# A change to a kernel

A Trainium2 kernel in raw Bass. Each change is traced through the code before it is run; then its result is given, and at the end why.

## The inputs

From the reference program:

~~~python
kernel_name = 'mk_gnn_resnorm_d4_gnn_r16_a645b5'
~~~

The reference program's inputs, by name, type and shape:

~~~text
x: float32 [3125, 64]
src: int32 [100000]
dst: int32 [100000]
edge_attr_4: float32 [100000, 4]
edge_type_9: int32 [100000]
node_vec: float32 [3125]
L0_gnn_Wq: float32 [64, 64]
L0_gnn_bq: float32 [64]
L0_gnn_Wk: float32 [64, 64]
L0_gnn_bk: float32 [64]
L0_gnn_Wv: float32 [64, 64]
L0_gnn_bv: float32 [64]
L0_gnn_Wo: float32 [64, 64]
L0_gnn_bo: float32 [64]
L0_gnn_Wf: float32 [64, 64]
L0_gnn_bf: float32 [64]
L0_gnn_gamma: float32 [64]
L0_gnn_beta: float32 [64]
L1_gnn_W: float32 [64, 64]
L1_gnn_We: float32 [3, 64]
L1_gnn_be: float32 [64]
L1_gnn_Wpre: float32 [192, 64]
L1_gnn_bpre: float32 [64]
L1_gnn_Wpost: float32 [832, 64]
L1_gnn_bpost: float32 [64]
L1_gnn_Wih: float32 [64, 192]
L1_gnn_bih: float32 [192]
L1_gnn_Whh: float32 [64, 192]
L1_gnn_bhh: float32 [192]
L2_gnn_W1a: float32 [64, 128]
L2_gnn_b1a: float32 [128]
L2_gnn_W1b: float32 [128, 128]
L2_gnn_b1b: float32 [128]
L2_gnn_W2a: float32 [128, 128]
L2_gnn_b2a: float32 [128]
L2_gnn_W2b: float32 [128, 128]
L2_gnn_b2b: float32 [128]
L2_gnn_Wlin: float32 [128, 64]
L2_gnn_blin: float32 [64]
L3_gnn_weights: float32 [3, 18, 64, 64]
L3_gnn_biases: float32 [3, 18, 64]
~~~

## The kernel

This version passes the check below. Parts that the changes do not touch are left out, as marked.

~~~python
from contextlib import ExitStack, nullcontext
import concourse.bass as bass
from concourse import mybir
F32 = mybir.dt.float32
BF16 = mybir.dt.bfloat16
I32 = mybir.dt.int32
I16 = mybir.dt.int16
U8 = mybir.dt.uint8
ALU = mybir.AluOpType
ACT = mybir.ActivationFunctionType
X_AXIS = mybir.AxisListType.X
P = 128
N, E, C, R = 3125, 100000, 64, 9
NB = 25
NP = NB * P
NV = N // NB
HEADS, HD = 4, 16
SLOTS = 16
REC = 6
EP, EW = 80, 1250
ROW = 125
NROW = E // ROW
NSTAGE = 2
# ... lines 24 to 31 stand in the diff
KV = 2 * C + 3
# ... lines 33 to 38 left out
def build(nc, a, out):
    dram = lambda name, shape, dt=F32: nc.dram_tensor(name, shape, dt, kind="Internal").ap()
# ... lines 41 to 43 left out
    sorted_dst = dram("sorted_dst", [E, 1], I32)
    sorted_rec = dram("sorted_rec", [E, REC], I32)
    tmin_tab = dram("tmin_tab", [NROW], I16)
# ... lines 47 to 52 stand in the diff
    x2_tab = dram("x2_tab", [NP, C])
    h1_tab = dram("h1_tab", [NP, 2 * C])
    cnt_tab = dram("cnt_tab", [NP, R])
    with ExitStack() as ctx:
        sb = lambda name, shape, dt=F32: ctx.enter_context(nc.sbuf_tensor(name, shape, dt))
        sem = lambda name: ctx.enter_context(nc.semaphore(name))
        arena = sb("arena", [P, 26600])
        def at(off, parts, *shape, dt=F32):
            n = 1
            for s in shape:
                n *= s
            v = arena[0:parts, off:off + n]
            if dt != F32:
                v = v.bitcast(dt)
            if len(shape) == 2:
                v = v.rearrange("p (a b) -> p a b", b=shape[1])
            if len(shape) == 3:
                v = v.rearrange("p (a b c) -> p a b c", b=shape[1], c=shape[2])
            return v
# ... lines 72 to 87 left out
        G = [at(0, P, SLOTS, KV), at(GBUF, P, SLOTS, KV)]
# ... lines 89 to 91 left out
        weighted = [at(6208, P, SLOTS, C + HEADS), at(21754, P, SLOTS, C + HEADS)]
        ownR = at(7296, P, NB, 3 * C)
        accV = at(12100, P, NB, C + HEADS)
# ... lines 95 to 102 stand in the diff
        accS = at(17300, P, NB, 2 * C)
# ... lines 104 to 123 left out
        T1 = sb("T1", [P, NP])
        T2 = sb("T2", [P, NP])
# ... lines 126 to 138 left out
        codes = sb("codes", [P, NB, 3])
        identB = sb("identB", [P, P], BF16)
# ... lines 141 to 153 left out
        oh_lo = sb("oh_lo", [ROW, 2, 4, P], BF16)
        oh_hi = sb("oh_hi", [ROW, 2, 4, NB * R], BF16)
# ... lines 156 to 162 stand in the diff
        slotI = sb("slotI", [P, SLOTS], I32)
# ... lines 164 to 172 left out
        reach = sb("reach", [P, BINS + 1])
# ... lines 174 to 178 left out
        smallI = sb("smallI", [P, 6, NB], I32)
        infoR = sb("infoR", [P, NB, 3], I32)
        bcast = sb("bcast", [NB, 2, P])
        cum = sb("cum", [P, 3, NB])
# ... lines 183 to 188 left out
        totI = sb("totI", [P, 3], I32)
        totF = sb("totF", [P, 2])
        nv = sb("nv", [P, NB])
        lsum = sb("lsum", [P, 2])
        ones = sb("ones", [P, P])
# ... lines 194 to 214 left out
        tp = ctx.enter_context(nc.psum_tensor("tp", [P, 2, 512], F32))
        mm = ctx.enter_context(nc.psum_tensor("mm", [P, 2, 512], F32))
        l3 = ctx.enter_context(nc.psum_tensor("l3", [P, 3, 512], F32))
        hist = ctx.enter_context(nc.psum_tensor("hist", [P, 512], F32))
# ... lines 219 to 221 left out
        w_in = sem("w_in")
# ... lines 223 to 258 stand in the diff
        attrsT_full, attrsT_ready, edge_terms = (sem(n) for n in ("attrsT_full", "attrsT_ready", "edge_terms"))
        lin_ready, lin_out = sem("lin_ready"), [sem(f"lin_out{u}") for u in range(2)]
        index_in, index_used = [sem(f"index_in{u}") for u in range(2)], sem("index_used")
        attrs_in = [sem(f"attrs_in{u}") for u in range(2)]
        h_ready, sq_ready, sums_full, hmax_ready, hmin_ready, sums_used = (
            sem(n) for n in ("h_ready", "sq_ready", "sums_full", "hmax_ready", "hmin_ready", "sums_used"))
# ... lines 265 to 296 left out
        recC = at(20330, EP, REC, dt=I32)
        unsorted = sb("unsorted", [P, 1], I32)
# ... lines 299 to 310 stand in the diff
        SI = lambda k: smallI[:, k, :]
# ... lines 312 to 316 left out
        def _(sp):
            dma = sp.dma_start
            row = lambda v: v.rearrange("(a n) -> a n", a=1)
            dma(dst_sb, a["dst"].rearrange("(p n) -> p n", p=EP)).then_inc(edges_in, 16)
            dst_rows = a["dst"].rearrange("(p n) -> p n", p=EP)
            dma(dst_next[0:EP - 1], dst_rows[1:, 0:1], allow_slow_non_contiguous=True).then_inc(edges_in, 16)
            dma(dst_next[EP - 1:], dst_rows[EP - 1:, EW - 1:]).then_inc(edges_in, 16)
# ... lines 324 to 331 left out
            with sp.If(flag > 0):
# ... lines 333 to 340 left out
                dma(rec_sb, sorted_rec.rearrange("(p n) c -> p n c", p=EP)).then_inc(resorted, 16)
            sp.wait_ge(dst_final, 1)
            dma(dst_tab.rearrange("(p n) -> p n", p=EP), dst_sb).then_inc(dst_out, 16)
            sp.wait_ge(tmin_cast, 1)
            dma(tmin_tab.rearrange("(p n) -> p n", p=EP), tmin_small).then_inc(tmin_out, 16)
            sp.wait_ge(tmin_out, 16)
            dma(tminB, row(tmin_tab).to_broadcast([P, NROW])).then_inc(tmin_in, 16)
            sp.wait_ge(rec_built, 1)
            dma(rec_tab[0:E, :].rearrange("(p n) c -> p n c", p=EP), rec_sb).then_inc(rec_out, 16)
            dma(rec_tab[E:, :].rearrange("(a n) c -> a (n c)", a=1), zrow[:].bitcast(I32)).then_inc(rec_out, 16)
            kv_rows = kv_tab.rearrange("(p b) c -> p b c", b=NB)
            for k, pair in enumerate(PAIRS):
# ... lines 353 to 364 stand in the diff
            sp.wait_ge(info_out, 16 * NB)
            own_rows = own_tab.rearrange("(p b) c -> p b c", b=NB)
            dma(infoR[:].bitcast(F32), own_rows[:, :, 3 * C:]).then_inc(info_in, 16)
# ... lines 368 to 374 stand in the diff
                dma(b_rows[:, pair[0]:pair[-1] + 1], sR[:, pair[0]:pair[-1] + 1]).then_inc(b_out, 16)
            def lin_rows(i, u):
                return lin_tab[u][bass.ds(i, 1)].rearrange("a p n -> (a p) n")
            def load_index(i, u):
                dma(lin[u][:, 0], lin_rows(i, u)[:, 0:SLOTS]).then_inc(index_in[u], 16)
            def load_attrs(i, u):
                dma(lin[u][:, 1:].rearrange("p k s -> p (k s)"), lin_rows(i, u)[:, SLOTS:]).then_inc(attrs_in[u], 16)
            pairs = sp.value_load(totI[0:1, 0:1], min_val=HI + 1, max_val=STEPS // 2 - 8)
            for u in range(2):
                sp.wait_ge(lin_out[u], 16 * (pairs + 1))
# ... lines 385 to 401 stand in the diff
                    if s >= 5:
                        sp.wait_ge(conv_full, s - 4)
                    dma(atL[s % 5], at_tab[s % NB]).then_inc(at_in[s % 5], 16)
        @block.gpsimd
        def _(pool):
# ... lines 407 to 455 left out
            for b in range(NB):
                pool.wait_ge(row_index, b // 5 + 1)
                gather(dstrow[:, b], dst_rows, SI(0)[:, b:b + 1]).then_inc(row_in[b // 5], 16)
# ... lines 459 to 461 left out
            pool.affine_select(out=Wslots[:], in_=Wslots[:], compare_op=ALU.is_ge, fill=0.0, base=0,
                               pattern=[[-3, SLOTS], [0, C]], channel_multiplier=1)
# ... lines 464 to 470 stand in the diff
                pool.wait_ge(stage_out[k], 16 * len(PAIRS[k::NSTAGE]))
            pool.wait_ge(rec_out, 32)
            def gather_loop(L, buf, table):
                pairs = pool.value_load(totI[0:1, 0:1], min_val=HI + 1, max_val=STEPS // 2 - 8)
# ... lines 475 to 494 left out
            pool.wait_ge(steps_in, 16)
            pool.wait_ge(codes_out, 16)
            gather_loop(LOOP0, G, kv_tab)
            pool.wait_ge(b_out, 16 * len(PAIRS))
            pairs = pool.value_load(totI[0:1, 0:1], min_val=HI + 1, max_val=STEPS // 2 - 8)
            with pool.Fori(0, pairs) as i:
                for u in range(2):
# ... lines 502 to 505 left out
                    pool.sem_inc(pool_steps, 1)
# ... lines 507 to 513 stand in the diff
                    scatter(x2_tab, infoR[:, b, 0:1], xN[:, b]).then_inc(x2_out, 16)
# ... lines 515 to 531 left out
        def _(pe):
# ... lines 533 to 561 left out
            with pe.If(flag > 0):
                with pe.Fori(0, EW) as i:
                    pe.wait_ge(column_ready, i + 1)
                    pe.matmul(l3[:, 2, 0:P], colF.to_broadcast([P, P]), ident[:], start=True, stop=True).then_inc(
# ... lines 566 to 575 left out
            pe.wait_ge(we_spread, 1)
# ... lines 577 to 611 stand in the diff
            pe.wait_ge(steps_in, 16)
# ... lines 613 to 615 left out
            pe.drain().then_inc(weighted_sums, 1)
            pe.drain().then_inc(at_full, 1)
            pairs = pe.value_load(totI[0:1, 0:1], min_val=HI + 1, max_val=STEPS // 2 - 8)
            with pe.Fori(0, pairs) as i:
                for u in range(2):
# ... lines 621 to 624 left out
                    with pe.If(new > 0):
                        pe.wait_ge(a_copied, finished(word))
# ... lines 627 to 631 left out
                    for s in range(SLOTS):
                        last = pe.matmul(wsum[u], ident[:], weighted[u][:, s], start=(s == 0), stop=(s == SLOTS - 1))
                    last.then_inc(weighted_sums, 1)
                    with pe.If(new > 0):
                        transpose_counts(finished(word))
            pe.wait_ge(ohA_ready, 2 * pairs + 1)
# ... lines 638 to 650 stand in the diff
            pe.wait_ge(mm_evac, ring["mm"])
# ... lines 652 to 654 left out
            def step1(i, u, with_hist):
                pe.wait_ge(attrs_in[u], 16 * (i + 1))
                pe.matmul(tp[0:3 * SLOTS, u, 0:P], eam[u].rearrange("p s k -> p (s k)"), ident[:],
                          start=True, stop=True).then_inc(attrsT_full, 1)
                pe.wait_ge(attrsT_ready, 2 * i + u + 1)
                pe.wait_ge(h_ready, 2 * i + u + 1)
                for j in range(2):
                    last = pe.matmul(mm[:, j, :], eaT[u], Wslots[:, 8 * j:8 * j + 8].rearrange("p s c -> p (s c)"),
                                     start=True, stop=True)
                last.then_inc(edge_terms, 1)
                for q in range(4 if with_hist else 0):
                    pe.wait_ge(hist_oh, 8 * i + 4 * u + q + 2)
                    for j in range(4):
                        last = pe.matmul(hist[:, 0:NB * R], oh_lo[:, q % 2, j], oh_hi[:, q % 2, j],
                                         start=False, stop=True, skip_group_check=True)
                    last.then_inc(hist_mm, 1)
                pe.wait_ge(sq_ready, 2 * i + u + 1)
                pe.wait_ge(sums_used, 2 * i + u + 1)
                for s in range(SLOTS):
                    last = pe.matmul(l3[:, u, 0:2 * C + R], ident[:], hh[u][:, s], start=(s == 0), stop=(s == SLOTS - 1))
                last.then_inc(sums_full, 1)
            pe.wait_ge(mm_evac, ring["mm"])
# ... lines 677 to 679 left out
            pe.matmul(l3[:, 1, 0:2 * C + R], zerosb[:, 0:P], zerosb[:, 0:2 * C + R], start=True, stop=True).then_inc(
                sums_full, 1)
            pairs = pe.value_load(totI[0:1, 0:1], min_val=HI + 1, max_val=STEPS // 2 - 8)
            with pe.Fori(0, HI) as i:
                for u in range(2):
                    step1(i, u, True)
# ... lines 686 to 692 stand in the diff
            pe.wait_ge(tp_evac, ring["tp"])
            for g in GROUPS:
# ... lines 695 to 701 stand in the diff
                for j, b in enumerate(pair):
# ... lines 703 to 708 left out
            def mlp(Wa, Wb, src, rows):
# ... lines 710 to 716 left out
                pe.wait_ge(mm_evac, ring["mm"])
            def conv(c, parts):
                pe.wait_ge(mm_evac, ring["mm"])
                pe.wait_ge(parts_ready, c + 1)
                w = parts.shape[2] * parts.shape[3]
                with pe.Fori(0, 5) as i:
                    for k in range(5):
                        pe.wait_ge(at_in[k], 16 * (i + 5 * c + 1))
                        pe.wait_ge(conv_evac, 5 * i + (k + 25 * c + 1))
                        for t in range(NB):
                            last = pe.matmul(conv_banks[k][:, 0:w], atL[k][:, cols(t)],
# ... lines 728 to 734 stand in the diff
            pe.wait_ge(z_done, 1)
# ... lines 736 to 740 left out
# ... lines 741 to 747 stand in the diff
                    pe.wait_ge(l3_used, b - 1)
                    pe.wait_ge(l3_usedA, b - 1)
                for j in range(3):
                    last = pe.matmul(rel_banks[b % 2][j][:, 0:6 * C], T1[0:C + 1, cols(b)],
                                     Wrel[:, 6 * j:6 * j + 6].rearrange("k r n -> k (r n)"), start=True, stop=True)
                last.then_inc(l3_full, 1)
        @block.scalar
        def _(act):
# ... lines 756 to 803 left out
            copy_all(T1, C)
# ... lines 805 to 822 stand in the diff
            pairs = act.value_load(totI[0:1, 0:1], min_val=HI + 1, max_val=STEPS // 2 - 8)
            with act.Fori(0, pairs) as i:
                for u in range(2):
# ... lines 826 to 837 left out
                    for j in range(0, 4, 2):
# ... lines 839 to 841 left out
                        for k in range(2):
                            last = act.activation(onehotA[:, j + k], distance[k], ACT.Relu,
# ... lines 844 to 847 left out
                    last.then_inc(ohA_ready, 1)
                    with act.If(new > 0):
                        copy_tiles(finished(word))
            act.wait_ge(ohA_summed, 2 * pairs + 1)
# ... lines 852 to 859 left out
# ... lines 860 to 867 stand in the diff
                        act.activation(rel_off[:, r], relation[u], ACT.Abs, bias=negrel[:, r:r + 1])
                    act.drain()
# ... lines 870 to 873 left out
                    for dst, bias, ready in ((hmax[u], neg[u], hmax_ready), (hmin[u], pos[u], hmin_ready)):
# ... lines 875 to 880 stand in the diff
# ... lines 881 to 917 left out
        def _(dve):
# ... lines 919 to 1036 left out
            for pair in PAIRS:
# ... lines 1038 to 1043 left out
                bank = mm[:, k % 2].rearrange("p (b c) -> p b c", c=4 * C)[:, 0:n]
# ... lines 1045 to 1048 left out
            dve.wait_ge(mm_full, ring["mm"] + 1)
            dve.tensor_copy(edgeB[:].rearrange("p a c -> p (a c)"), mm[:, ring["mm"] % 2, 0:4 * C])
            dve.tensor_copy(Wslots[:], bm(mm[0:3 * SLOTS, ring["mm"] % 2, 5 * C:6 * C], SLOTS)).then_inc(w_spread, 1)
            ts(lsum[:, 1:2], mm[:, ring["mm"] % 2, 4 * C:4 * C + 1], 1.0 / N, None, op0=ALU.mult).then_inc(mm_evac, 1)
# ... lines 1053 to 1055 left out
            for g in range(0, NB, 5):
                dve.wait_ge(row_in[g // 5], 16 * 5)
                tt(cmp_row[:, g:g + 5], dstrow[:, g:g + 5], bc(nodeF[:, g:g + 5], ROW), ALU.is_lt)
# ... lines 1059 to 1070 stand in the diff
            tt(S(END_), S(START_), S(DEG_), ALU.add)
            d()
            tt(at_least, bc(S(BIN_), BINS + 1), bm(binF[:], NB), ALU.is_ge)
            d()
# ... lines 1075 to 1081 stand in the diff
            tt(pairsN, pairsN, earlier, ALU.mult)
            infoN = ownN[:, :, 3 * C:].bitcast(I32)
            dve.tensor_copy(infoN[:, :, 0], nodeI[:])
            dve.tensor_copy(infoN[:, :, 1], S(START_))
# ... lines 1086 to 1092 stand in the diff
            d()
# ... lines 1094 to 1121 stand in the diff
            d()
            ts(SI(5)[0:NB, 0:1], S(MAXD_)[0:NB, 0:1], float(SLOTS - 1), None, op0=ALU.add)
# ... lines 1124 to 1126 left out
            dve.tensor_copy(S(NIT_)[0:NB, 0:1], SI(5)[0:NB, 1:2])
# ... lines 1128 to 1138 stand in the diff
            d()
            tt(slotOK[:], slotOK[:], bc(cum[:, 2], SLOTS), ALU.is_lt)
# ... lines 1141 to 1152 left out
            tt(fval[:, 1, 0:NB - 1], fval[:, 0, 1:NB], fval[:, 0, 0:NB - 1], ALU.subtract)
# ... lines 1154 to 1160 stand in the diff
            tt(ind3, bc(gF[:], NB), bm(cum[:, 0], SP_), ALU.is_ge)
            ts(totI[:, 0:1], totI[:, 1:2], 1, None, op0=ALU.logical_shift_right)
# ... lines 1163 to 1179 left out
            ts(tabF[:, 1], tabF[:, 1], 0.0, float(SLOTS), op0=ALU.max, op1=ALU.min)
# ... lines 1181 to 1187 stand in the diff
            dve.wait_ge(hist_in, 32)
# ... lines 1189 to 1339 left out
            zp = small[:, ZP_:ZP_ + 4, :].rearrange("p a b -> p (a b)").rearrange("p (b h) -> p b h", h=HEADS)
            ts(zp, accV[:, :, C:], 1.0, None, op0=ALU.add)
            d()
# ... lines 1343 to 1349 stand in the diff
            for g in GROUPS:
# ... lines 1351 to 1362 left out
            d()
# ... lines 1364 to 1370 stand in the diff
            for pair in PAIRS:
                k = ring["mm"]
# ... lines 1373 to 1376 left out
                dve.tensor_copy(sR[:, s], v[:, :, C:2 * C]).then_inc(ab_done, 1)
# ... lines 1378 to 1384 left out
            dve.memset(hmin[1], BIG)
# ... lines 1386 to 1391 stand in the diff
                blk = block_in(before)
                row_of = lambda acc: acc[:, bass.ds(blk, 1), :]
# ... lines 1394 to 1397 left out
                tt(v_, v_, l3[:, u:u + 1, 2 * C:2 * C + R], ALU.add).then_inc(sums_used, 1)
                dve.wait_ge(hmax_ready, g + 1)
                red_(red[:, 0:C], hmax[u].rearrange("p s c -> p c s"), X_AXIS, ALU.max)
                dve.wait_ge(hmin_ready, g + 1)
# ... lines 1402 to 1407 left out
            def step1(i, u, with_hist):
                blk = block_in(word[u])
                h = hh[u][:, :, 0:C]
                wait_rows(LOOP1, u)
                tt(h, G1[u], aR[:, bass.ds(blk, 1), :].to_broadcast([P, SLOTS, C]), ALU.add).then_inc(index_used, 1)
                dve.wait_ge(attrs_in[u], 16 * (i + 1))
                prepare_step(2 * i + u + 1, 1 - u)
                d().then_inc(LOOP1.free, 1)
                tt(h, h, bc(ewm[u], C), ALU.mult)
                d()
                dve.wait_ge(edge_terms, 2 * i + u + 1)
                tt(h, h, mm[:].rearrange("p a (s c) -> p (a s) c", c=C), ALU.add).then_inc(h_ready, 1)
                for q in range(4 if with_hist else 0):
                    dve.wait_ge(hist_mm, 8 * i + 4 * u + q + 1)
                    for j in range(4):
                        t = bass.ds(16 * (2 * i + u) + 4 * q + j, 1)
# ... lines 1424 to 1429 stand in the diff
                for u in range(2):
                    step1(i, u, True)
            with dve.Fori(HI, pairs) as i:
                for u in range(2):
# ... lines 1434 to 1439 stand in the diff
            ts(S(LOGD_), S(DEGR_), 1.0, None, op0=ALU.max)
# ... lines 1441 to 1455 left out
                tt(agg[:, :, dst], src, bm(rowsB[:, 2], NB), ALU.add)
# ... lines 1457 to 1463 stand in the diff
                s = slice(g[0], g[-1] + 1)
                v = mm[:, k % 2].rearrange("p (b c) -> p b c", c=2 * C)[:, 0:len(g)]
                tt(mpR[:, s], mpR[:, s], v[:, :, 0:C], ALU.add)
                tt(sR[:, s], v[:, :, C:2 * C], bc(S(RATIO_)[:, s], C), ALU.mult).then_inc(mm_evac, 1)
# ... lines 1468 to 1474 stand in the diff
            ask(d())
# ... lines 1476 to 1488 left out
            d()
# ... lines 1490 to 1496 stand in the diff
                dve.memset(acc, 0.0)
                begin_loop(L)
                pairs = dve.value_load(totI[0:1, 0:1], min_val=HI + 1, max_val=STEPS // 2 - 8)
# ... lines 1500 to 1555 left out
            tt(sR, sR, bm(rowsB[:, 3], NB), ALU.add)
# ... lines 1557 to 1563 stand in the diff
            cnts = cntR.rearrange("p b a r -> p b (a r)")
            red_(S(CNTT_), cnts, X_AXIS, ALU.add)
# ... lines 1566 to 1569 left out
            for lo, hi, b in ((lo, hi, b) for lo, hi in PARTS for b in range(lo, hi)):
                dve.wait_ge(l3_full, b + 1)
                for j in range(2):
                    last = tt(prodL3[b % 2][:, 6 * C * j:6 * C * (j + 1)].rearrange("p (r c) -> p r c", c=C),
# ... lines 1574 to 1609 left out
~~~

## The check

Each version is built for the chip and then run in the instruction-level simulator with its race detector on. The run must end, and the outputs must be finite and agree with the reference within bounds. A version can fail by a data race, a semaphore race, a deadlock, NaN or inf, wrong values, a read of memory that it has not written, or a refusal by the build. The simulator fills memory that was never written with NaN and refuses most reads of bytes that still belong to an earlier tile.

## Change 1, to the kernel above

~~~diff
--- before.py
+++ after.py
@@ -24,8 +24,8 @@
 STEPS = 6400
 SP_ = STEPS // P
 HI = 25
-GT = 9
-GW = GT * P
+GW = 512
+DIGITS = (0, 3, 8, 11, 16, 19, 22)
 BINS = 64
 BIG = 1.0e30
 EPS = 1e-5
@@ -47,6 +47,7 @@
     step_tab = dram("step_tab", [STEPS], I16)
     kv_tab = dram("kv_tab", [NP, KV])
     at_tab = dram("at_tab", [NB, P, NP], BF16)
+    at_pack = dram("at_pack", [NB, P, GW], I32)
     own_tab = dram("own_tab", [NP, OWN])
     b_tab = dram("b_tab", [NP, C])
     lin_tab = [dram(f"lin_tab{u}", [STEPS // 2, P, LREC]) for u in range(2)]
@@ -95,8 +96,9 @@
         onehotA = at(19450, P, 4 * GW // 2, dt=BF16).rearrange("p (s c) -> p s c", s=4)
         onehot = at(13800, P, 4 * GW, dt=BF16).rearrange("p (r s c) -> p r s c", r=2, s=4)
         colI = at(18408, P, GW // 2, dt=I16)
-        atS = at(23450, P, NP // 2, dt=BF16)
-        packed = at(25050, P, GW, dt=I32)
+        atS = at(23450, P, GW, dt=I32)
+        packed = at(25050, P, GW)
+        place = at(26190, P, NB, len(DIGITS))
         hsrc = at(19450, ROW, NROW, dt=I32)
         accMx = at(14100, P, NB, C)
         accMn = at(15700, P, NB, C)
@@ -156,7 +158,8 @@
         part = sb("hist_part", [ROW, NROW])[:]
         code = sb("hist_code", [ROW, NROW])[:]
         htyp = at(22650, ROW, NROW, dt=I32)
-        zerosb = sb("zerosb", [P, GW // 3], BF16)
+        zerosb = sb("zerosb", [P, GW], BF16)
+        edge_sums = sb("edge_sums", [P, 3, NB])
         ident = sb("ident", [P, P])
         nodeI = sb("nodeI", [P, NB], I32)
         nodeF = sb("nodeF", [P, NB])
@@ -223,36 +226,38 @@
         tmin_cast, tmin_out, tmin_in = sem("tmin_cast"), sem("tmin_out"), sem("tmin_in")
         rec_built, rec_out = sem("rec_built"), sem("rec_out")
         row_index, row_in = sem("row_index"), [sem(f"row_in{k}") for k in range(5)]
-        start_done, ends_shifted = sem("start_done"), sem("ends_shifted")
-        bins_ready, bins_summed, rank_done = sem("bins_ready"), sem("bins_summed"), sem("rank_done")
+        plan_done, STARTS, BINNED, RANKS, CODES, MAXIMA, ROUNDS, WORDS = sem("plan_done"), 1, 2, 3, 4, 5, 6, 7
+        plan_sums, ENDS, BINS_OVER, MAXIMA_T, ROUNDS_OVER = sem("plan_sums"), 1, 2, 3, 4
         info_out, info_in = sem("info_out"), sem("info_in")
-        deg_done, degT_full, nit_done, cum_full = sem("deg_done"), sem("degT_full"), sem("nit_done"), sem("cum_full")
-        steps_done, steps_out, steps_in = sem("steps_done"), sem("steps_out"), sem("steps_in")
+        steps_out, steps_in = sem("steps_out"), sem("steps_in")
         tp_full, tp_evac = sem("tp_full"), sem("tp_evac")
         mm_full, mm_evac = sem("mm_full"), sem("mm_evac")
         act_q, act_r = sem("act_q"), sem("act_r")
         stage_out = [sem(f"stage_out{k}") for k in range(NSTAGE)]
         stage_ready, we_spread = sem("stage_ready"), sem("we_spread")
         own_in = sem("own_in")
-        x1_done, x2_done, wv_done, ab_done, agg_done, out_done = (
-            sem(n) for n in ("x1_done", "x2_done", "wv_done", "ab_done", "agg_done", "out_done"))
+        x_done, X1, X2, X3 = sem("x_done"), 1, 2, 3
+        sums_done, WV, AGG, OUT = sem("sums_done"), 1, 2, 3
+        ab_done = sem("ab_done")
         b_out, x2_out, h1_out = sem("b_out"), sem("x2_out"), sem("h1_out")
         z_done = sem("z_done")
         edge_full = sem("edge_full")
         hist_in, hist_oh, hist_mm, hist_done, hist_out = (
             sem(n) for n in ("hist_in", "hist_oh", "hist_mm", "hist_done", "hist_out"))
         cnt_in = sem("cnt_in")
-        x3_done, l3_full, l3_used, final_done, final_out = (
-            sem(n) for n in ("x3_done", "l3_full", "l3_used", "final_done", "final_out"))
+        l3_full, l3_used, final_done, final_out = (sem(n) for n in ("l3_full", "l3_used", "final_done", "final_out"))
         ones_back = sem("ones_back")
         l3_usedA, counts_ready, prod_summed = sem("l3_usedA"), sem("counts_ready"), sem("prod_summed")
         pool_steps = sem("pool_steps")
-        codes_done, codes_out = sem("codes_done"), sem("codes_out")
+        codes_out = sem("codes_out")
         col_ready = sem("col_ready")
         oh_ready, oh_summed = sem("oh_ready"), sem("oh_summed")
         ohA_operands, ohA_ready, ohA_summed = sem("ohA_operands"), sem("ohA_ready"), sem("ohA_summed")
         weighted_ready, weighted_sums = sem("weighted_ready"), sem("weighted_sums")
-        a_copied, a_bytes = sem("a_copied"), sem("a_bytes")
+        a_copied = sem("a_copied")
+        pack_in, pack_split, pack_cast, at_stored = (
+            sem(n) for n in ("pack_in", "pack_split", "pack_cast", "at_stored"))
+        edges_counted, edges_known = sem("edges_counted"), sem("edges_known")
         at_full, at_ready, at_out = sem("at_full"), sem("at_ready"), sem("at_out")
         at_in = [sem(f"at_in{k}") for k in range(5)]
         parts_ready, conv_full, conv_evac = sem("parts_ready"), sem("conv_full"), sem("conv_evac")
@@ -299,12 +304,17 @@
         hsrc_q = at(20250, ROW, NROW, dt=I32)
         WMAX = 64 * (NB - 1) + 32 + SLOTS
         finished = lambda word: nc.s_assert_within(word >> 6, 1, NB - 1)
-        at_banks = [tp[:, 0], tp[:, 1], mm[:, 0], mm[:, 1]]
         rel_banks = [[l3[:, 0], l3[:, 1], l3[:, 2]], [mm[:, 0], mm[:, 1], hist[:]]]
         conv_banks = [l3[:, 0], l3[:, 1], l3[:, 2], hist[:], mm[:, 1]]
         distance = [T1[:, GW * k:GW * (k + 1)] for k in range(2)]
         wsum = [hist[:, 0:C + HEADS], hist[:, 256:256 + C + HEADS]]
-        a_blk = T2[:, 0:3 * GW // 2].bitcast(BF16).rearrange("p (k c) -> p k c", k=3)
+        a_un = T1[:, 0:NP // 2].bitcast(BF16)
+        a_un3 = a_un[:, 0:6 * GW].rearrange("p (k h c) -> p h k c", h=2, c=GW)
+        pack_sb = T1[:, NP // 2:NP // 2 + GW].bitcast(I32)
+        even_sb = T1[:, NP // 2 + GW:NP // 2 + 2 * GW].bitcast(I32)
+        odd_sb = T1[:, NP // 2 + 2 * GW:NP // 2 + 3 * GW].bitcast(I32)
+        top_sb = at(12640, P, P, dt=I32)
+        digits_of = lambda t: t.bitcast(U8).rearrange("p (c k) -> p k c", k=4)
         (K_, CNT_, START_, END_, DEG_, BIN_, BLKMAX_, RANK_, PER_, RB_, DEGR_, PTR_, REM_, MAXD_, NIT_, ZP_,
          SAFE_, HAS_, RATIO_, MU_, VAR_, STD_, LOGD_, CNTT_) = range(24)
         S = lambda k: small[:, k, :]
@@ -353,12 +363,12 @@
                 s, b = k % NSTAGE, slice(pair[0], pair[-1] + 1)
                 sp.wait_ge(stage_ready, k + 1)
                 dma(kv_rows[:, b, 0:2 * C], stage[:, s, 0:len(pair)]).then_inc(stage_out[s], 16)
-            sp.wait_ge(rank_done, 1)
+            sp.wait_ge(plan_done, RANKS)
             dma(hsrc, a["src"].rearrange("(p n) -> p n", p=ROW)).then_inc(hist_in, 16)
             dma(htyp, a["edge_type_9"].rearrange("(p n) -> p n", p=ROW)).then_inc(hist_in, 16)
-            sp.wait_ge(codes_done, 1)
+            sp.wait_ge(plan_done, CODES)
             dma(kv_rows[:, :, 2 * C:], codes[:]).then_inc(codes_out, 16)
-            sp.wait_ge(steps_done, 1)
+            sp.wait_ge(plan_done, WORDS)
             dma(step_tab.rearrange("(p n) -> p n", p=P), tabI[:]).then_inc(steps_out, 16)
             sp.wait_ge(steps_out, 16)
             dma(stepW[:], row(step_tab)).then_inc(steps_in, 16)
@@ -368,7 +378,7 @@
             dma(ownR, own_rows[:, :, 0:3 * C]).then_inc(own_in, 16)
             for b in range(NB):
                 sp.wait_ge(at_ready, b + 2)
-                dma(at_tab[b], atS).then_inc(at_out, 16)
+                dma(at_pack[b], atS).then_inc(at_out, 16)
             b_rows = b_tab.rearrange("(p b) c -> p b c", b=NB)
             for k, pair in enumerate(PAIRS):
                 sp.wait_ge(ab_done, k + 1)
@@ -385,17 +395,25 @@
             for u in range(2):
                 load_index(0, u)
                 load_attrs(0, u)
-            with sp.Fori(0, pairs - 1) as i:
+            sp.wait_ge(at_out, 16 * (NB + 1))
+            def load_step(i, u):
+                sp.wait_ge(index_used, 2 * i + u + 1)
+                load_index(i + 1, u)
+                sp.wait_ge(hmin_ready, 2 * i + u + 2)
+                load_attrs(i + 1, u)
+            with sp.Fori(0, HI) as i:
+                sp.wait_ge(pack_split, i + 1)
+                dma(pack_sb, at_pack[bass.ds(i, 1)].rearrange("a p n -> (a p) n")).then_inc(pack_in, 16)
                 for u in range(2):
-                    sp.wait_ge(index_used, 2 * i + u + 1)
-                    load_index(i + 1, u)
-                    sp.wait_ge(hmin_ready, 2 * i + u + 2)
-                    load_attrs(i + 1, u)
+                    load_step(i, u)
+            with sp.Fori(HI, pairs - 1) as i:
+                for u in range(2):
+                    load_step(i, u)
             sp.wait_ge(hist_done, 1)
             dma(cnt_tab.rearrange("(p b) c -> p b c", b=NB),
                 histo[:].rearrange("p (b c) -> p b c", c=R)).then_inc(hist_out, 16)
-            sp.wait_ge(at_out, 16 * (NB + 1))
-            sp.wait_ge(x2_done, 1)
+            sp.wait_ge(at_stored, 16 * (NB + 1))
+            sp.wait_ge(x_done, X2)
             big = sp.value_load(totI[0:1, 2:3], min_val=0, max_val=1)
             with sp.If(big < 1):
                 for s in range(2 * NB):
@@ -464,7 +482,7 @@
             pool.drain()
             pool.affine_select(out=Wslots[:], in_=Wslots[:], compare_op=ALU.is_ge, fill=0.0, base=2,
                                pattern=[[3, SLOTS], [0, C]], channel_multiplier=-1).then_inc(w_diag, 1)
-            pool.wait_ge(rank_done, 1)
+            pool.wait_ge(plan_done, RANKS)
             for b in range(NB):
                 scatter(own_tab, SI(3)[:, b:b + 1], ownN[:, b]).then_inc(info_out, 16)
             for k in range(NSTAGE):
@@ -507,7 +525,7 @@
                     for s in range(SLOTS):
                         with (pool.If(left >= s + 1) if s else nullcontext()):
                             gather(G1[u][:, s], b_tab, row_of[u][:, s:s + 1]).then_inc(LOOP1.rows_landed[u], 16)
-            pool.wait_ge(x2_done, 1)
+            pool.wait_ge(x_done, X2)
             big = pool.value_load(totI[0:1, 2:3], min_val=0, max_val=1)
             with pool.If(big > 0):
                 for b in range(NB):
@@ -577,35 +595,30 @@
             product_group([(P, (C * j, C * (j + 1)), [(WeB[:, j], Wedge[:])]) for j in range(4)]
                           + [(P, (4 * C, 4 * C + 1), [(ones[0:NV, :], lsum[0:NV, 0:1])]),
                              (3 * SLOTS, (5 * C, 6 * C), [(WeR[:].rearrange("p s k -> p (s k)"), Wedge[:])])])
-            pe.wait_ge(start_done, 1)
+            pe.wait_ge(plan_done, STARTS)
             pe.matmul(l3[0:P - 1, 1, 0:1], ident[:, 1:P], S(START_)[:, 0:1], start=True, stop=True).then_inc(
-                ends_shifted, 1)
-            pe.wait_ge(bins_ready, 1)
+                plan_sums, 1)
+            pe.wait_ge(plan_done, BINNED)
             pe.matmul(l3[:, 2, 0:BINS], triU[:], own_bin[:], start=True, stop=False)
-            pe.matmul(l3[:, 2, 0:BINS], ones[:], reach[:, 1:], start=False, stop=True).then_inc(bins_summed, 1)
-            pe.wait_ge(deg_done, 1)
-            pe.transpose(l3[0:NB, 0, 0:P], S(BLKMAX_), ident[:]).then_inc(degT_full, 1)
-            pe.wait_ge(nit_done, 1)
+            pe.matmul(l3[:, 2, 0:BINS], ones[:], reach[:, 1:], start=False, stop=True).then_inc(plan_sums, 1)
+            pe.wait_ge(plan_done, MAXIMA)
+            pe.transpose(l3[0:NB, 0, 0:P], S(BLKMAX_), ident[:]).then_inc(plan_sums, 1)
+            pe.wait_ge(plan_done, ROUNDS)
             pe.matmul(l3[:, 1, 0:NB], bcast[:, 0], triI[:], start=True, stop=True)
             pe.matmul(l3[:, 1, NB:2 * NB], bcast[:, 0], triE[:], start=True, stop=True)
             pe.matmul(l3[:, 1, 2 * NB:3 * NB], bcast[:, 1], ident[0:NB, 0:NB], start=True, stop=True).then_inc(
-                cum_full, 1)
+                plan_sums, 1)
             def clear_counts():
-                for j in range(3):
-                    pe.matmul(l3[:, j, 0:GW // 3], zerosb[:, 0:P], zerosb[:], start=True, stop=True)
+                pe.matmul(l3[:, 0, :], zerosb[:, 0:P], zerosb[:], start=True, stop=True)
             def count_slots(hot):
                 for j in range(4):
-                    for b3 in range(3):
-                        last = pe.matmul(l3[:, b3, 0:GW // 3], identB[:], hot[:, j, b3 * (GW // 3):(b3 + 1) * (GW // 3)],
-                                         start=False, stop=True, skip_group_check=True)
+                    last = pe.matmul(l3[:, 0, :], identB[:], hot[:, j], start=False, stop=True, skip_group_check=True)
                 return last
             def transpose_counts(done):
                 pe.wait_ge(at_ready, done)
-                pe.wait_ge(a_bytes, done)
-                for t in range(NB):
-                    bank = at_banks[t // 8].bitcast(BF16)
-                    k, c = divmod(t, GT)
-                    last = pe.transpose(bank[:, (t % 8) * P:(t % 8 + 1) * P], a_blk[:, k, c * P:(c + 1) * P], identB[:])
+                pe.wait_ge(a_copied, done)
+                for c in range(GW // P):
+                    last = pe.transpose(tp[:, 0, c * P:(c + 1) * P], packed[:, c * P:(c + 1) * P], ident[:])
                 last.then_inc(at_full, 1)
             pe.wait_ge(tp_evac, ring["tp"])
             pe.wait_ge(mm_evac, ring["mm"])
@@ -638,13 +651,13 @@
             count_slots(onehotA).then_inc(ohA_summed, 1)
             transpose_counts(NB)
             pe.wait_ge(at_ready, NB + 1)
-            pe.wait_ge(wv_done, 1)
+            pe.wait_ge(sums_done, WV)
             transpose_all(lambda b: sR[:, b])
             pe.wait_ge(ones_back, 1)
             for g in GROUPS:
                 product_group([(P, (C * j, C * (j + 1)), [(T1[0:C + 1, cols(b)], Wo[:])])
                                for j, b in enumerate(g)])
-            pe.wait_ge(x1_done, 1)
+            pe.wait_ge(x_done, X1)
             transpose_all(lambda b: x1R[:, b])
             for g in GROUPS:
                 product_group([(C, (0, P * len(g)), [(W1[:], T2[0:C, g[0] * P:(g[-1] + 1) * P])])])
@@ -686,7 +699,9 @@
             with pe.Fori(HI, pairs) as i:
                 for u in range(2):
                     step1(i, u, False)
-            pe.wait_ge(agg_done, 1)
+            pe.wait_ge(edges_counted, 1)
+            pe.matmul(l3[:, 2, 0:1], ones[:], totF[:, 0:1], start=True, stop=True).then_inc(edges_known, 1)
+            pe.wait_ge(sums_done, AGG)
             for h in range(2):
                 for g in GROUPS:
                     transpose_group([agg[:, b, 2 * h:2 * h + 2].rearrange("p a c -> p (a c)") for b in g])
@@ -695,7 +710,7 @@
                 product_group([(P, (P * j, P * (j + 1)),
                                 [(aggT[h][:, cols(b)], Wagg[:, h].rearrange("p a c -> p (a c)")) for h in range(2)])
                                for j, b in enumerate(g)])
-            pe.wait_ge(out_done, 1)
+            pe.wait_ge(sums_done, OUT)
             transpose_all(lambda b: sR[:, b])
             for pair in PAIRS:
                 parts = []
@@ -728,7 +743,7 @@
                                              parts[:, t].rearrange("p k c -> p (k c)"),
                                              start=(t == 0), stop=(t == NB - 1))
                         last.then_inc(conv_full, 1)
-            pe.wait_ge(x2_done, 1)
+            pe.wait_ge(x_done, X2)
             big = pe.value_load(totI[0:1, 2:3], min_val=0, max_val=1)
             with pe.If(big < 1):
                 conv(0, parts2)
@@ -741,7 +756,7 @@
             mlp(W2a, W2b, lambda b: h1R[:, b], P)
             for g in GROUPS:
                 product_group([(P, (C * j, C * (j + 1)), [(hT[:, cols(b)], Wlin[:])]) for j, b in enumerate(g)])
-            pe.wait_ge(x3_done, 1)
+            pe.wait_ge(x_done, X3)
             transpose_all(lambda b: x1R[:, b])
             for b in range(NB):
                 if b >= 2:
@@ -805,18 +820,12 @@
             act.wait_ge(x_in, 32)
             act.activation(nv[:], nv[:], ACT.Ln, bias=ones[:, 0:1], accum_out=lsum[:, 0:1]).then_inc(edge_full, 1)
             def copy_counts(done):
-                act.activation(packed.rearrange("p (a c) -> p a c", a=3), l3[:, :, 0:GW // 3], ACT.Copy)
-                act.drain().then_inc(a_copied, 1)
                 act.wait_ge(at_full, done)
-                act.activation(a_blk, packed.bitcast(U8).rearrange("p (c k) -> p k c", k=4)[:, 0:3],
-                               ACT.Copy).then_inc(a_bytes, 1)
+                act.activation(packed, l3[:, 0, :], ACT.Copy).then_inc(a_copied, 1)
             def copy_tiles(done):
                 act.wait_ge(at_out, 16 * done)
                 act.wait_ge(at_full, done + 1)
-                for j, bank in enumerate(at_banks):
-                    n = min(8 * P, NP - 8 * P * j)
-                    last = act.activation(atS[:, 8 * P * j:8 * P * j + n], bank[:, 0:n // 2].bitcast(BF16), ACT.Copy)
-                last.then_inc(at_ready, 1)
+                act.activation(atS, tp[:, 0, :], ACT.Copy).then_inc(at_ready, 1)
             act.wait_ge(steps_in, 16)
             act.drain().then_inc(at_ready, 1)
             act.drain().then_inc(at_out, 16)
@@ -860,8 +869,17 @@
             std()
             copy_all(T2, C)
             pairs = act.value_load(totI[0:1, 0:1], min_val=HI + 1, max_val=STEPS // 2 - 8)
-            with act.Fori(0, pairs) as i:
-                for u in range(2):
+            def unpack(i):
+                act.wait_ge(pack_split, i + 2)
+                act.wait_ge(at_stored, 16 * (i + 1))
+                sums = lambda k: edge_sums[:, k, bass.ds(i, 1)]
+                act.activation(a_un3[:, 0], digits_of(even_sb)[:, 0:3], ACT.Copy, accum_out=sums(0))
+                act.activation(a_un3[:, 1], digits_of(odd_sb)[:, 0:3], ACT.Copy, accum_out=sums(1))
+                act.activation(a_un[:, 6 * GW:], digits_of(top_sb)[:, 0], ACT.Copy, accum_out=sums(2))
+                act.drain().then_inc(pack_cast, 1)
+                act.dma_start(at_tab[bass.ds(i, 1)].rearrange("a p n -> (a p) n"), a_un).then_inc(at_stored, 16)
+            def step1(i, u, with_unpack):
+                if True:
                     act.wait_ge(attrsT_full, 2 * i + u + 1)
                     act.activation(eaT[u], tp[0:3 * SLOTS, u, 0:P], ACT.Copy).then_inc(attrsT_ready, 1)
                     for r in range(R):
@@ -875,6 +893,15 @@
                         for s in range(SLOTS):
                             last = act.activation(dst[:, s], hh[u][:, s, 0:C], ACT.Identity, bias=bias[:, s:s + 1])
                         last.then_inc(ready, 1)
+                if with_unpack:
+                    unpack(i)
+            with act.Fori(0, HI) as i:
+                for u in range(2):
+                    step1(i, u, u == 0)
+            with act.Fori(HI, pairs) as i:
+                for u in range(2):
+                    step1(i, u, False)
+            act.wait_ge(at_stored, 16 * (NB + 1))
             asked()
             act.activation(S(LOGD_), S(LOGD_), ACT.Ln, bias=ones[:, 0:1]).then_inc(act_r, 1)
             asked()
@@ -1059,12 +1086,12 @@
                 d()
                 red_(S(CNT_)[:, g:g + 5], cmp_row[:, g:g + 5], X_AXIS, ALU.add)
             d()
-            stt(out=S(START_), in0=S(K_), scalar=float(ROW), in1=S(CNT_), op0=ALU.mult, op1=ALU.add).then_inc(start_done, 1)
+            stt(out=S(START_), in0=S(K_), scalar=float(ROW), in1=S(CNT_), op0=ALU.mult, op1=ALU.add).then_inc(plan_done, 1)
             dve.memset(S(DEG_), 0.0)
             tt(earlier, bc(binF[:, 0:NB], NB), bm(binF[:, 0:NB], NB), ALU.is_gt)
             d()
             tt(S(DEG_)[:, 0:NB - 1], S(START_)[:, 1:], S(START_)[:, 0:NB - 1], ALU.subtract)
-            dve.wait_ge(ends_shifted, 1)
+            dve.wait_ge(plan_sums, ENDS)
             tt(S(DEG_)[0:P - 1, NB - 1:], l3[0:P - 1, 1, 0:1], S(START_)[0:P - 1, NB - 1:], ALU.subtract)
             d()
             ts(S(BIN_), S(DEG_), float(BINS - 1), None, op0=ALU.min)
@@ -1075,7 +1102,7 @@
             red_(reach[:], at_least.rearrange("p b k -> p k b"), X_AXIS, ALU.add)
             d()
             tt(own_bin[:], reach[:, 0:BINS], reach[:, 1:], ALU.subtract)
-            d().then_inc(bins_ready, 1)
+            d().then_inc(plan_done, 1)
             tt(pairsN, bc(S(BIN_), NB), bm(S(BIN_), NB), ALU.is_equal)
             tt(binned, bc(S(BIN_), BINS), bm(binF[:, 0:BINS], NB), ALU.is_equal)
             d()
@@ -1086,7 +1113,7 @@
             dve.tensor_copy(infoN[:, :, 2], S(END_))
             d()
             red_(S(CNT_), pairsN, X_AXIS, ALU.add)
-            dve.wait_ge(bins_summed, 1)
+            dve.wait_ge(plan_sums, BINS_OVER)
             tt(binned, binned, bm(l3[:, 2, 0:BINS], NB), ALU.mult)
             d()
             red_(S(RANK_), binned, X_AXIS, ALU.add)
@@ -1094,28 +1121,32 @@
             tt(S(RANK_), S(RANK_), S(CNT_), ALU.add)
             d()
             dve.tensor_copy(SI(1), S(RANK_))
-            ts(S(PER_), S(RANK_), float(GW), None, op0=ALU.is_ge)
-            ts(S(RB_), S(RANK_), float(2 * GW), None, op0=ALU.is_ge)
-            d()
-            ts(S(ZP_), S(RB_), 65280.0, 1.0, op0=ALU.mult, op1=ALU.add)
-            tt(S(RB_), S(PER_), S(RB_), ALU.add)
-            d()
-            stt(out=codes[:, :, 0], in0=S(RB_), scalar=-float(GW), in1=S(RANK_), op0=ALU.mult, op1=ALU.add)
-            stt(out=codes[:, :, 1], in0=S(PER_), scalar=255.0, in1=S(ZP_), op0=ALU.mult, op1=ALU.add)
+            d()
+            ts(SI(0), SI(1), GW - 1, None, op0=ALU.bitwise_and)
+            ts(SI(5), SI(1), 9, None, op0=ALU.logical_shift_right)
+            dve.memset(place[:, :, 0], 1.0)
+            d()
+            dve.tensor_copy(codes[:, :, 0], SI(0))
+            dve.tensor_copy(S(PER_), SI(5))
+            d()
+            for k in range(1, len(DIGITS)):
+                ts(place[:, :, k], S(PER_), float(k), float(2 ** DIGITS[k] - 2 ** DIGITS[k - 1]), op0=ALU.is_ge, op1=ALU.mult)
+            d()
+            red_(codes[:, :, 1], place, X_AXIS, ALU.add)
             ts(SI(2), SI(1), 7, None, op0=ALU.logical_shift_right)
             ts(SI(4), SI(1), 127, None, op0=ALU.bitwise_and)
             d()
-            stt(out=SI(3), in0=SI(4), scalar=float(NB), in1=SI(2), op0=ALU.mult, op1=ALU.add).then_inc(rank_done, 1)
+            stt(out=SI(3), in0=SI(4), scalar=float(NB), in1=SI(2), op0=ALU.mult, op1=ALU.add).then_inc(plan_done, 1)
             d()
             dve.tensor_copy(codes[:, :, 2], SI(3))
-            d().then_inc(codes_done, 1)
+            d().then_inc(plan_done, 1)
             tt(pairsN, bc(binF[:, 0:NB], NB), bm(SI(2), NB), ALU.is_equal)
             d()
             tt(pairsN, pairsN, bm(S(DEG_), NB), ALU.mult)
             d()
             red_(S(BLKMAX_), pairsN, X_AXIS, ALU.max)
-            d().then_inc(deg_done, 1)
-            dve.wait_ge(degT_full, 1)
+            d().then_inc(plan_done, 1)
+            dve.wait_ge(plan_sums, MAXIMA_T)
             red_(S(MAXD_)[0:NB, 0:1], l3[0:NB, 0, 0:P], X_AXIS, ALU.max)
             d()
             ts(S(MAXD_)[0:NB, 0:1], S(MAXD_)[0:NB, 0:1], 1.0, None, op0=ALU.max)
@@ -1128,11 +1159,10 @@
             d()
             dve.tensor_copy(bcast[:, 0], S(NIT_)[0:NB, 0:1].to_broadcast([NB, P]))
             dve.tensor_copy(bcast[:, 1], S(MAXD_)[0:NB, 0:1].to_broadcast([NB, P]))
-            d().then_inc(nit_done, 1)
-            dve.wait_ge(cum_full, 1)
+            d().then_inc(plan_done, 1)
+            dve.wait_ge(plan_sums, ROUNDS_OVER)
             dve.tensor_copy(cum[:].rearrange("p a b -> p (a b)"), l3[:, 1, 0:3 * NB])
             d()
-            red_(totF[:, 0:1], cum[:, 2], X_AXIS, ALU.max)
             tt(nitB[:], cum[:, 0], cum[:, 1], ALU.subtract)
             d()
             tt(slotOK[:], bm(slotF[:], NB), bc(nitB[:], SLOTS), ALU.mult)
@@ -1154,7 +1184,6 @@
             red_(tabF[:, 0], ind3, X_AXIS, ALU.add)
             d()
             tt(ind3, bc(gF[:], NB), bm(cum[:, 0], SP_), ALU.is_equal)
-            ts(totI[:, 2:3], totF[:, 0:1], 255.0, None, op0=ALU.is_gt)
             d()
             red_(tabF[:, 2], ind3[:, :, 0:NB - 1], X_AXIS, ALU.add)
             d()
@@ -1181,7 +1210,7 @@
             stt(out=tabF[:, 0], in0=tabF[:, 2], scalar=32.0, in1=tabF[:, 0], op0=ALU.mult, op1=ALU.add)
             d()
             tt(tabI[:], tabF[:, 0], tabF[:, 1], ALU.add)
-            d().then_inc(steps_done, 1)
+            d().then_inc(plan_done, 1)
             dve.wait_ge(rec_out, 32)
             for u in range(2):
                 dve.memset(G[u], 0.0)
@@ -1343,7 +1372,7 @@
             dve.reciprocal(zp, zp)
             d()
             tt(sR.rearrange("p b (h c) -> p b h c", h=HEADS), accV[:, :, 0:C].rearrange("p b (h c) -> p b h c", h=HEADS),
-               zp.unsqueeze(3).to_broadcast([P, NB, HEADS, HD]), ALU.mult).then_inc(wv_done, 1)
+               zp.unsqueeze(3).to_broadcast([P, NB, HEADS, HD]), ALU.mult).then_inc(sums_done, 1)
             dve.memset(T1[C:C + 1], 1.0)
             dve.memset(T2[C:C + 1], 1.0).then_inc(ones_back, 1)
             own = lambda k: ownR[:, :, k * C:(k + 1) * C]
@@ -1364,7 +1393,7 @@
             tt(x1R[:], x1R[:], own(2), ALU.add)
             d()
             layernorm(x1R[:], x1R[:])
-            d().then_inc(x1_done, 1)
+            d().then_inc(x_done, 1)
             for g in GROUPS:
                 n = P * len(g)
                 mm_take(lambda bank: dve.tensor_copy(T1[0:C, g[0] * P:g[0] * P + n], bank[0:C, 0:n]))
@@ -1386,6 +1415,9 @@
             d().then_inc(hmax_ready, 1)
             d().then_inc(hmin_ready, 1)
             d().then_inc(hist_mm, 2)
+            d().then_inc(pack_split, 1)
+            d().then_inc(pack_cast, 1)
+            d().then_inc(at_stored, 16)
             d().then_inc(h_ready, 1)
             d().then_inc(sums_used, 1)
             def add_step(g, u):
@@ -1424,6 +1456,13 @@
                         ts(oh_lo[:, q % 2, j], laneI[0:ROW], part[:, t], None, op0=ALU.is_equal)
                         last = ts(oh_hi[:, q % 2, j], codeI[0:ROW], code[:, t], None, op0=ALU.is_equal)
                     last.then_inc(hist_oh, 1)
+                if with_hist and u == 0:
+                    dve.wait_ge(pack_in, 16 * (i + 1))
+                    dve.wait_ge(pack_cast, i + 1)
+                    ts(even_sb, pack_sb, 0x070707, None, op0=ALU.bitwise_and)
+                    ts(odd_sb, pack_sb, 3, 0x071F1F, op0=ALU.logical_shift_right, op1=ALU.bitwise_and)
+                    ts(top_sb, pack_sb[:, 0:P], 22, 3, op0=ALU.logical_shift_right, op1=ALU.bitwise_and)
+                    d().then_inc(pack_split, 1)
                 add_step(2 * i + u, 1 - u)
                 end_step(u)
             with dve.Fori(0, HI) as i:
@@ -1434,6 +1473,9 @@
                     step1(i, u, False)
             d()
             add_step(2 * pairs, 1)
+            dve.wait_ge(pack_cast, NB + 1)
+            red_(totF[:, 0:1], edge_sums[:].rearrange("p k b -> p (k b)"), X_AXIS, ALU.add)
+            d().then_inc(edges_counted, 1)
             dve.wait_ge(hist_mm, 8 * HI + 2)
             dve.tensor_copy(histo[:], hist[:, 0:NB * R]).then_inc(hist_done, 1)
             ts(S(HAS_), S(DEGR_), 0.0, None, op0=ALU.is_gt)
@@ -1457,7 +1499,11 @@
             d()
             for dst in range(3):
                 tt(agg[:, :, dst], agg[:, :, dst], bc(S(HAS_), C), ALU.mult)
-            d().then_inc(agg_done, 1)
+            d().then_inc(sums_done, 1)
+            dve.wait_ge(edges_known, 1)
+            ts(totI[:, 2:3], l3[:, 2, 0:1], float(E), None, op0=ALU.is_lt)
+            dve.wait_ge(at_stored, 16 * (NB + 1))
+            dve.memset(T1[C:C + 1], 1.0)
             for g in GROUPS:
                 k = ring["mm"]
                 dve.wait_ge(mm_full, k + 1)
@@ -1468,7 +1514,7 @@
                 ring["mm"] += 1
             d()
             tt(sR, sR, mpR, ALU.add)
-            d().then_inc(out_done, 1)
+            d().then_inc(sums_done, 1)
             for pair in PAIRS:
                 n = len(pair)
                 mm_take(lambda bank: dve.tensor_copy(flat3(gates[:, pair[0]:pair[-1] + 1]), bank[:, 0:4 * C * n]))
@@ -1490,7 +1536,7 @@
             dve.tensor_copy(x1R[:], sR)
             d()
             layernorm(xN[:], x1R[:])
-            d().then_inc(x2_done, 1)
+            d().then_inc(x_done, 1)
             def sum_loop(L, buf, acc, w):
                 for u in range(2):
                     dve.memset(buf[u], 0.0)
@@ -1557,7 +1603,7 @@
             d()
             layernorm(x1R[:], sR)
             dve.memset(T1[C:C + 1], 1.0)
-            d().then_inc(x3_done, 1)
+            d().then_inc(x_done, 1)
             dve.wait_ge(cnt_in, 16 * NB)
             dve.tensor_copy(cntR[:, :, 1], accT[:])
             d()
~~~

### Trace

1. Hunks in order.
- Constants: `GW` goes from 1152 to 512, seven `DIGITS`. New DRAM `at_pack` [25,128,512] I32.
- Arena: `atS` is I32, 23450–23962; `packed` fp32, 25050–25562; `place` 26190–26365. `zerosb` is 512 wide; new `edge_sums` [P,3,25].
- Semaphores: `plan_done`, `plan_sums`, `x_done`, `sums_done` replace one-shot ones; `pack_in`, `pack_split`, `pack_cast`, `at_stored`, `edges_counted`, `edges_known` are new.
- Views `a_un`, `pack_sb`, `even_sb`, `odd_sb` in T1; `top_sb` at 12640.
- SP: packed tiles stored, then reloaded in the first 25 pairs. Pool: waits renamed.
- PE: counts in l3 bank 0, four fp32 transposes into tp bank 0, one sum matmul into l3 bank 2.
- ACT: `copy_counts`, `copy_tiles`, `unpack`. DVE: new codes, digit split, edge total, late `totI[:, 2:3]`, T1 ones row rewritten.

2. Merged semaphores: can a wait be met by the wrong increment? `plan_done` is incremented only by DVE, in text order: START, bins, rank (`SI(3)`), codes, block maxima, rounds, words, giving 1..7, matching STARTS..WORDS. `plan_sums` comes only from PE, 1..4 in the order ends, bins, transpose, cumulative. `x_done` is X1, X2, X3 from three `d()` calls; `sums_done` is the `sR` multiply, agg, out. One in-order engine feeds each, so each threshold names one increment.

3. Code values. Rank r gives column `r & 511` and digit `r >> 9`. `place` sums 1 + (8-1) + (256-8) + ..., telescoping to 2^DIGITS[k], exact in fp32. Rank 3199: digit 6, column 127, value 2^22. Every value is a power of two, exact in bf16. `d()` stands between the integer copy, the shifts, the copies, the `place` products and the reduction, so same-engine reads are covered. `codes` is complete before `d().then_inc(plan_done, 1)` for CODES.

4. Arena. `onehot` takes 13800 + 2048 = 15848, `onehotA` 19450 + 1024 = 20474, `colI` 256 words: all shrink. `place` ends at 26365, below 26600. Its neighbours there during planning are left out; the new `packed` ends at 25562, clear of it.

5. PSUM counting. `clear_counts` writes 512 fp32 = 2048 bytes, one bank, with `start=True`; `count_slots` adds with `start=False`. This is bank 0 only, as `copy_counts` reads `l3[:, 0, :]`. The Trainium skill's PSUM page limits a matmul output to one bank; 512 columns is exactly that. Every digit sum stays below 2^24 as long as no field overflows, so accumulation is exact.

6. Could `packed` be overwritten while PE transposes it? `copy_counts(d)` does `act.wait_ge(at_full, done)`. Initially `at_full` is 1, so d=1 passes; d=2 needs the transposes of 1. PE waits `at_ready >= d` and `a_copied >= d`. At d=1 `at_ready` is 1 from the drain; at d=2 it needs `copy_tiles(1)`, the reader of tp. For d=25 the same holds. No cycle: `copy_counts(d)` needs `transpose(d-1)`, which needs `copy_tiles(d-2)`.

7. `atS` to `at_pack`: `copy_tiles(d)` waits `at_out >= 16*d`, so the store of d-1 has ended; SP waits `at_ready >= b+2`. SP then waits `at_out` 16*26 before any reload, ordering the DRAM read after all stores.

8. Bits. Fields are 0–2, 3–7, 8–10, 11–15, 16–18, 19–21, 22–23. Mask 0x070707 keeps digits 0, 2, 4 in bytes 0, 1, 2. After a shift by 3, 0x071F1F keeps digits 1, 3, 5. The shift by 22 with mask 3 is digit 6, only 128 columns. `a_un3` puts digit 2k+h at (2k+h)*512; the top lands at 3072..3199. Block 4*digit + c equals rank >> 7, which is the tile `atL[k][:, cols(t)]` expects. Overflow in a field lowers the digit sum below E and sets `big`.

9. Split pipeline by hand. DVE preloads `pack_split`=1, `pack_cast`=1, `at_stored`=16.
- i=0: SP passes `pack_split >= 1`, loads; DVE waits `pack_in` 16, `pack_cast` 1, splits, `pack_split`=2; ACT waits 2 and `at_stored` 16, casts, `pack_cast`=2, stores, 32.
- i=12: SP 13, DVE 208 and 13, ACT 14 and 208.
- i=24: SP 25, DVE 400 and 25, ACT 26 and 400; ends at `pack_cast`=26, `at_stored`=416 = 16*26, the final waits.

Only one `pack_in` and one `at_stored` transfer is in flight at a time, so partial DMA increments cannot stand in for another transfer.

10. Deadlock? SP reaches iteration i after `hmin_ready >= 2i+1`, meaning ACT finished step 2i-1. ACT enters that after `unpack(i-1)`, which needs DVE's split in step 2i-2, which needs SP iteration i-1. DVE at step 2i waits `pack_in` only after issuing `h_ready` for 2i, and ACT's step 2i-1 needs nothing later. The chain goes backwards in i and closes at the preloads.

11. The DMA in `unpack` is issued by ACT with no semaphore wait after the casts. Can it read `a_un` early? `act.drain()` stands directly before `act.dma_start`. The Trainium skill's PSUM page says a drain waits for the engine to go fully idle, so the three casts have landed.

12. T1 users. At the preloads DVE has taken the a/b products, issued by PE after its earlier T1 reads. Afterwards ACT waits `at_stored` 416 before going on. DVE waits `at_stored` too, then `dve.memset(T1[C:C+1], 1.0)`. Does that hit `aggT`, which ACT may be filling once AGG is signalled? The definition of `aggT` is left out. The old code kept no ones-row rewrite between agg and out, so a later `T1[0:C+1]` product would only work if T1's row 64 survived agg; the printed lines show no collision. The memset precedes OUT, with `d()` between.

13. Edge total. `unpack` writes all 75 columns of `edge_sums`, each from `accum_out`; DVE waits `pack_cast` 26 before reducing. PE multiplies by ones into l3 bank 2, which step 1 leaves alone (it uses banks u = 0, 1). DVE waits `edges_known`, then writes `totI[:, 2:3]` before X2; SP, Pool and PE load it after X2. ACT's later lines are left out.

14. `top_sb` at 12640–12768 lies in `accV`, last needed for `sR` before layer 1. Other tenants there are left out. The two added tensors cost about 0.6 KB; the total cannot be formed.

15. Weighing: no printed line breaks an order, a shape or a value. The riskiest new access is the T1 reuse by `a_un` and the ones-row rewrite, closed by the `at_stored` waits on ACT and DVE, with `aggT` and the tenant of 12640 remaining unseen. The forecast is that the version passes.

Verdict before the run: it passes the check (chance of passing: 74 in 100).

### Result

The version passed the check. It also gave the right result on a Trainium2 chip.

## Why change 1 passed

A near version failed with a data race:

~~~text
RaceCondition: Single-core race (core 0)
READ(smallI) without proper synchronization with prior op WRITE(smallI) which is DVE instruction #124, but this READ is only synchronized with DVE instructions through #123.
Prior Instruction I-5221 : DVE TensorCopy out=[dt.int32@smallI_set+25:[[150, 128], [1, 25]]] in=[dt.float32@small_set+175:[[600, 128], [1, 25]]] 
[cut]
~~~

From that version to this one:

~~~diff
--- before.py
+++ after.py
@@ -1122,4 +1122,5 @@
             d()
             dve.tensor_copy(SI(1), S(RANK_))
+            d()
             ts(SI(0), SI(1), GW - 1, None, op0=ALU.bitwise_and)
             ts(SI(5), SI(1), 9, None, op0=ALU.logical_shift_right)
~~~

The easiest place to break is the new rank split. `dve.tensor_copy(SI(1), S(RANK_))` is now followed by two integer operations that read `SI(1)`: `ts(SI(0), SI(1), GW - 1, ...)` and `ts(SI(5), SI(1), 9, ...)`. The `d()` between them keeps it right. The near version lacks exactly that line. Its message names I-5221, a DVE TensorCopy into `smallI` at offset 25, which is slot 1, from `small` at offset 175, which is 175/25 = slot 7, `RANK_`. The read is synchronized only through DVE #123 while the write is #124. The reading instruction is cut; it is likely the `bitwise_and`.

The rule comes from the message and from the Trainium skill's VectorE page, which measured a Vector operation reading stale bytes of the previous one when no semaphore stood between; what the near version does on a chip is not shown. In the passing kernel before the change the same copy stood, but its neighbours read `S(RANK_)`, and two `d()` came before `SI(2)` was taken from `SI(1)`.

The split pipeline also holds: the preloads of `pack_split`, `pack_cast` and `at_stored` give 1, 1 and 16, ending at 26, 26 and 416.

The trace in hindsight. The forecast was right. Step 3 decided it: it names the `d()` between the integer copy and the shifts, though step 15 ranked the T1 reuse as riskier. Its numbers recount: rank 3199 gives digit 6, column 127, value 2^22. The waits in steps 6, 7, 9 and 10 recount too. One false phrase, in step 14: "two added tensors". Only `edge_sums` is new, 300 bytes per partition; `zerosb` grows from 384 to 512 bf16, 256 bytes, so 556 in all. Steps 4, 12 and 14 rested on left-out lines: the arena tenants near `place` and `top_sb`, and the definition of `aggT`. The pass settles those doubts for the simulator, and the chip run gave the right result.

To carry over. When a change makes Vector operations read a buffer that the operation just before them wrote, check that a drain or semaphore wait stands between, even on the same engine; an older neighbour that read a different buffer may have hidden the need.
